# A change to a kernel

A Trainium2 kernel in raw Bass. Each change is traced through the code before it is run; then its result is given, and at the end why.

## The inputs

From the reference program:

~~~python
kernel_name = 'mk_sandwich_d1_jaxref_r4_2120cc'
_drawn_inputs = setup_inputs
def setup_inputs(seed: int=0):
    np.random.seed(seed)
    _w = jnp.asarray
    def _L0_attn_setup():
        import jax, jax.numpy as jnp
        import numpy as np
        DIM = 512
        HIDDEN = 1024
        BATCH = 4
        SEQ = 512
        key = jax.random.key(seed)
        ks = jax.random.split(key, 4)
        scale_in = 1.0 / np.sqrt(DIM)
        scale_out = 1.0 / np.sqrt(HIDDEN)
        return {'x': jax.random.normal(ks[0], (BATCH, SEQ, DIM), dtype=jnp.float32), 'W_in': jax.random.normal(ks[1], (HIDDEN, DIM), dtype=jnp.float32) * scale_in, 'b_in': jnp.zeros((HIDDEN,), dtype=jnp.float32), 'W_out': jax.random.normal(ks[2], (DIM, HIDDEN), dtype=jnp.float32) * scale_out, 'b_out': jnp.zeros((DIM,), dtype=jnp.float32), 'gamma': jnp.ones((HIDDEN,), dtype=jnp.float32), 'beta': jnp.zeros((HIDDEN,), dtype=jnp.float32)}
    _L0_attn_in = _L0_attn_setup()
    def _L0_ffn_setup():
        import jax, jax.numpy as jnp
        import numpy as np
        B, S, H, I = (1, 64, 512, 1536)
        def _quantized_matmul(x, w, scale):
            wq = w.astype(jnp.float8_e4m3fn).astype(x.dtype)
            y = jnp.einsum('bsi,io->bso', x, wq)
            return y * scale
        key = jax.random.key(seed)
        ks = jax.random.split(key, 7)
        return {'x': jax.random.normal(ks[0], (B, S, H), dtype=jnp.float32), 'gate_w': jax.random.normal(ks[1], (H, I), dtype=jnp.float32) * 0.02, 'up_w': jax.random.normal(ks[2], (H, I), dtype=jnp.float32) * 0.02, 'down_w': jax.random.normal(ks[3], (I, H), dtype=jnp.float32) * 0.02, 'gate_scale': jax.random.uniform(ks[4], (I,), dtype=jnp.float32, minval=0.5, maxval=1.5), 'up_scale': jax.random.uniform(ks[5], (I,), dtype=jnp.float32, minval=0.5, maxval=1.5), 'down_scale': jax.random.uniform(ks[6], (H,), dtype=jnp.float32, minval=0.5, maxval=1.5)}
    _L0_ffn_in = _L0_ffn_setup()
    _d = {'L0_attn_x': _L0_attn_in['x'], 'L0_attn_W_in': _L0_attn_in['W_in'], 'L0_attn_b_in': _L0_attn_in['b_in'], 'L0_attn_W_out': _L0_attn_in['W_out'], 'L0_attn_b_out': _L0_attn_in['b_out'], 'L0_attn_gamma': _L0_attn_in['gamma'], 'L0_attn_beta': _L0_attn_in['beta'], 'L0_ffn_gate_w': _L0_ffn_in['gate_w'], 'L0_ffn_up_w': _L0_ffn_in['up_w'], 'L0_ffn_down_w': _L0_ffn_in['down_w'], 'L0_ffn_gate_scale': _L0_ffn_in['gate_scale'], 'L0_ffn_up_scale': _L0_ffn_in['up_scale'], 'L0_ffn_down_scale': _L0_ffn_in['down_scale']}
    _x0 = _d['L0_attn_x']
    _d['L0_attn_x'] = jax.random.normal(jax.random.fold_in(jax.random.key(seed), 1), (2, 1024, 512), dtype=_x0.dtype)
    del _x0
    return _d
def setup_inputs(seed=0):
    import zlib
    import numpy as np
    out = dict(_drawn_inputs(seed))
    spreads = {'L0_attn_b_in': (0.0, 0.1),
     'L0_attn_b_out': (0.0, 0.1),
     'L0_attn_gamma': (1.0, 0.2),
     'L0_attn_beta': (0.0, 0.1)}
    factors = {}
    for name, (base, spread) in spreads.items():
        noise = np.random.default_rng([zlib.crc32(name.encode()), seed]).standard_normal(out[name].shape)
        drawn = base * np.exp(spread * noise) if base else spread * noise
        out[name] = jnp.asarray(drawn.astype(out[name].dtype))
    for name, factor in factors.items():
        out[name] = (out[name] * factor).astype(out[name].dtype)
    return out
~~~

## The kernel

This version passes the check below. Parts that the changes do not touch are left out, as marked.

~~~python
from contextlib import ExitStack
import concourse.bass as bass
from concourse import mybir
P = 128
F32 = mybir.dt.float32
F32R = mybir.dt.float32r
I32 = mybir.dt.int32
ALU = mybir.AluOpType
ACT = mybir.ActivationFunctionType
AX_X = mybir.AxisListType.X
LN_EPS = 1e-5
EXPONENT_BITS = 0x7F800000
LEAST_NORMAL = 2.0 ** -6
ROUNDING_CONSTANT = 1.5 * 2.0 ** 20
E4M3FN_OVERFLOW = 464.0
HUGE = 1e38
class Queue:
    def __init__(self):
        self.items = {"sync": [], "tensor": [], "vector": [], "scalar": [], "gpsimd": []}
        self.added = 0
    def add(self, engine, slot, emit, rank=1):
        self.added += 1
        self.items[engine].append((slot, rank, self.added, emit))
    def emit(self, engine, eng, n):
        for _, _, _, emit in sorted(self.items[engine], key=lambda item: item[:3]):
            emit(eng, n)
        take_out(eng)
TAKEN = {}
def take(eng, sem, count=1):
    seen = TAKEN.get(sem.name, (0, sem))[0] + count
    TAKEN[sem.name] = (seen, sem)
    eng.wait_ge(sem, seen)
def take_out_one(eng):
    if TAKEN:
        seen, sem = TAKEN.pop(next(iter(TAKEN)))
        eng.sem_inc(sem, -seen)
def take_out(eng):
    while TAKEN:
        take_out_one(eng)
def pass_on(eng, sem):
    eng.sem_inc(sem, 1)
def recurrent_sandwich_kernel(nc, x, w_in_t, w_out_t, b_in, beta, gamma, b_out, gate_w, up_w, down_w,
                              gate_scale, up_scale, down_scale, identity, out):
    batch, seq, dim = x.shape
    hidden = w_in_t.shape[1]
    inner = gate_w.shape[1]
    KD = dim // P
    KH = hidden // P
    KI = inner // P
    T = 128
    NB = seq // T
    CH = KH * batch
    TOK = batch * T
    SLICES = 4
    TS = T // SLICES
    HALF = dim // 2
# ... lines 57 to 59 left out
    with ExitStack() as ctx:
        def sb(name, shape, dt=F32):
            return ctx.enter_context(nc.sbuf_tensor(name, shape, dt))
        def ps(name, shape):
            return ctx.enter_context(nc.psum_tensor(name, shape, F32))
        def sem(name):
            return ctx.enter_context(nc.semaphore(name))
        w_in_sb = sb("w_in_sb", [P, KD, hidden])
        w_out_sb = sb("w_out_sb", [P, KH, dim])
        gate_q = sb("gate_q", [P, KD, inner], F32R)
        up_q = sb("up_q", [P, KD, inner], F32R)
# ... lines 71 to 76 left out
        gate_scale_cols = sb("gate_scale_cols", [P, KI])
        up_scale_sb = sb("up_scale_sb", [P, KI])
# ... lines 79 to 81 left out
        RAW = 3
# ... lines 83 to 92 left out
        NP = len(pieces)
# ... lines 94 to 98 left out
        pairs = sb("pairs", [P, T, CH, 2])
        states = sb("states", [P, CH, T])
        x_res = sb("x_res", [P, batch, dim])
# ... lines 102 to 104 left out
        x1_hi = sb("x1_hi", [P, KD, TOK], F32R)
        x1_lo = sb("x1_lo", [P, KD, TOK], F32R)
        NF = 3
        sigm = sb("sigm", [P, NF, TOK])
        gated = sb("gated", [P, NF, TOK])
        fused = sb("fused", [P, NF, TOK])
        fused_hi = sb("fused_hi", [P, NF, TOK], F32R)
        fused_lo = sb("fused_lo", [P, NF, TOK], F32R)
# ... lines 113 to 119 left out
        NG = 3
        gate_up = [ps(f"gate_up{i}", [P, 2, TOK]) for i in range(NG)]
# ... lines 122 to 127 left out
        s_raw_free = [sem(f"s_raw_free{i}") for i in range(RAW)]
        s_piece_ready = sem("s_piece_ready")
        s_converted = {who: sem(f"s_converted_by_{who}") for who in ("gpsimd", "vector")}
        s_pool_self = sem("s_pool_self")
        s_self = {w: sem(f"s_self_{w}") for w in ("x", "y", "r", "z", "fused", "pieces", "rounding", "setup")}
# ... lines 133 to 135 left out
        s_guarded = sem("s_guarded")
# ... lines 137 to 154 left out
        s_wide_free = [sem(f"s_wide_free{i}") for i in range(4)]
        s_gate_up_free = [sem(f"s_gate_up_free{i}") for i in range(NG)]
        s_y_psum = sem("s_y_psum")
        s_x_res = sem("s_x_res")
        s_x_res_free = sem("s_x_res_free")
        s_y_norm = sem("s_y_norm")
        s_x1 = sem("s_x1")
        s_x1_norm = sem("s_x1_norm")
# ... lines 163 to 165 left out
        s_x1_split = sem("s_x1_split")
        s_x1_split_free = sem("s_x1_split_free")
        s_gate_up = sem("s_gate_up")
        s_sigm = sem("s_sigm")
        s_fused = sem("s_fused")
        s_fused_free = sem("s_fused_free")
        s_fused_split = sem("s_fused_split")
        s_fused_split_free = sem("s_fused_split_free")
        s_z_psum = sem("s_z_psum")
        s_z_norm = sem("s_z_norm")
        s_out_ready = sem("s_out_ready")
# ... lines 177 to 180 left out
                def halves(eng, n, half=half):
                    eng.bn_stats(stats[w][:, b, half, :], src[:, b, half * HALF:(half + 1) * HALF]).then_inc(
                        s_self[w], 1)
                q.add("vector", halves_at[half], halves)
            def aggregate(eng, n):
                take(eng, s_self[w], 2)
                eng.bn_aggr(mean_var[w][:, b, :], stats[w][:, b, :, :].rearrange("p h s -> p (h s)")).then_inc(
                    s_mv[w], 1)
            q.add("vector", whole_at, aggregate)
            def root(eng, n):
                take(eng, s_mv[w])
                eng.tensor_scalar(var_eps[w][:, b:b + 1], mean_var[w][:, b, 1:2], LN_EPS, 1.0, ALU.add,
                                  ALU.mult).then_inc(s_pool_self, 1)
                take(eng, s_pool_self)
                eng.tensor_tensor(rstd[w][:, b:b + 1], var_eps[w][:, b:b + 1], minus_half[:, 0:1],
                                  ALU.pow).then_inc(s_rstd[w], 1)
            q.add("gpsimd", whole_at, root)
        def ln_apply(eng, w, dst, src, b):
            take(eng, s_rstd[w])
            return eng.tensor_scalar(dst[:, b, :], src[:, b, :], mean_var[w][:, b, 0:1], rstd[w][:, b:b + 1],
                                     ALU.subtract, ALU.mult)
        def setup(q):
            def loads(eng, n):
                eng.dma_start(x_in[:, :, :], x_blocks[0]).then_inc(s_x_in, 16)
                eng.dma_start(ident[:, :], identity).then_inc(s_ident_in, 16)
                eng.dma_start(cols[:, 0, :], b_in).then_inc(s_small_in, 16)
                eng.dma_start(cols[:, 1, :], beta).then_inc(s_small_in, 16)
                eng.dma_start(cols[:, 2, :], gamma).then_inc(s_small_in, 16)
                eng.dma_start(gate_scale_cols[:, :], gate_scale).then_inc(s_const_in, 16)
                eng.dma_start(up_scale_sb[:, :], up_scale).then_inc(s_const_in, 16)
                eng.dma_start(w_in_sb[:, :, :], w_in_t.rearrange("(k p) h -> p k h", p=P)).then_inc(s_w_in_in, 16)
            q.add("sync", 0, loads)
            def late_loads(eng, n):
                eng.dma_start(b_out_rows[:, :], b_out.to_broadcast([P, dim])).then_inc(s_const_in, 16)
                eng.dma_start(down_scale_rows[:, :], down_scale.to_broadcast([P, dim])).then_inc(s_const_in, 16)
                eng.dma_start(w_out_sb[:, :, :], w_out_t.rearrange("(k p) d -> p k d", p=P)).then_inc(s_w_out_in, 16)
            q.add("sync", 1, late_loads)
            def first_vector(eng, n):
                eng.memset(warm[:, :], 0.0).then_inc(s_warm, 1)
                eng.memset(factors[:, :, :], 0.0).then_inc(s_self["setup"], 1)
                eng.memset(pairs[:, 0, :, :], 0.0).then_inc(s_self["setup"], 1)
                take(eng, s_self["setup"], 2)
                pass_on(eng, s_setup)
            q.add("vector", 0, first_vector)
            def first_pool(eng, n):
                eng.memset(minus_half[:, :], -0.5).then_inc(s_pool_self, 1)
                take(eng, s_pool_self)
                take(eng, s_setup)
            q.add("gpsimd", 0, first_pool)
            def small_vector(eng, n):
                take(eng, s_small_in, 48)
                eng.tensor_tensor(u_bias[:, :], cols[:, 0, :], cols[:, 1, :], ALU.add).then_inc(s_self["setup"], 1)
                for b in range(batch):
                    eng.tensor_copy(factors[:, b:CH:batch, 1], cols[:, 2, :]).then_inc(s_self["setup"], 1)
                take(eng, s_self["setup"], 1 + batch)
                pass_on(eng, s_scale_ready)
            q.add("vector", 3, small_vector)
            def warm_up(eng, n):
                take(eng, s_warm)
                eng.activation(warm[:, 0:1], warm[:, 1:2], ACT.Sigmoid)
                take(eng, s_scale_ready)
            q.add("scalar", 0, warm_up)
        def by_pool(i):
            return i % 3 != 2
        GATE_UP_PIECES = NP - KI
        LAST_POOL_GATE_UP = max(i for i in range(GATE_UP_PIECES) if by_pool(i))
        assert not by_pool(GATE_UP_PIECES - 1) and not by_pool(NP - 1)
        def convert(q, i, slot):
            src, dst = pieces[i]
            r = i % RAW
            on_pool = by_pool(i)
            def load(eng, n):
                take(eng, s_raw_free[r])
                eng.dma_start(raw[:, r, :], src).then_inc(s_raw_in[r], 16)
            q.add("sync", slot, load)
            def binade(eng, n):
                take(eng, s_raw_in[r], 16)
                eng.tensor_scalar(rounder[:, r, :].bitcast(I32), raw[:, r, :].bitcast(I32), EXPONENT_BITS, None,
                                  ALU.bitwise_and).then_inc(s_self["pieces"], 1)
            q.add("vector", slot, binade)
            def peak(eng, n):
                eng.tensor_reduce(peaks[:, i:i + 1], raw[:, r, :], AX_X, ALU.max,
                                  apply_absolute_value=True).then_inc(s_self["pieces"], 1)
            q.add("vector", slot + 1, peak)
            def constant(eng, n):
                take(eng, s_self["pieces"], 2)
                eng.tensor_scalar(rounder[:, r, :], rounder[:, r, :], LEAST_NORMAL, ROUNDING_CONSTANT, ALU.max,
                                  ALU.mult).then_inc(s_piece_ready if on_pool else s_self["rounding"], 1)
            q.add("vector", slot + 2, constant)
            def add_constant(eng, n):
                me = s_pool_self if on_pool else s_self["rounding"]
                take(eng, s_piece_ready if on_pool else s_self["rounding"])
                eng.tensor_tensor(raw[:, r, :], raw[:, r, :], rounder[:, r, :], ALU.add).then_inc(me, 1)
            def take_off(eng, n):
                me = s_pool_self if on_pool else s_self["rounding"]
                take(eng, me)
                eng.tensor_tensor(dst, raw[:, r, :], rounder[:, r, :], ALU.subtract).then_inc(me, 1)
            def report(eng, n):
                take(eng, s_pool_self if on_pool else s_self["rounding"])
                if i < NP - RAW:
                    pass_on(eng, s_raw_free[r])
                if i == LAST_POOL_GATE_UP or i >= GATE_UP_PIECES:
                    pass_on(eng, s_converted["gpsimd" if on_pool else "vector"])
            who = "gpsimd" if on_pool else "vector"
            q.add(who, slot + 3, add_constant)
            q.add(who, slot + (3 if on_pool else 4), take_off)
            q.add(who, slot + (3 if on_pool else 5), report)
        def guard_weights(q, slot, first, end, poisoned):
            def steps(eng, n):
                def step(ins):
                    ins.then_inc(s_self["setup"], 1)
                    take(eng, s_self["setup"])
                step(eng.tensor_reduce(guard[:, 0:1], peaks[:, first:end], AX_X, ALU.max))
                step(eng.tensor_scalar(guard[:, 1:2], guard[:, 0:1], E4M3FN_OVERFLOW, E4M3FN_OVERFLOW, ALU.max,
                                       ALU.subtract))
                step(eng.tensor_scalar(guard[:, 2:3], guard[:, 1:2], HUGE, HUGE, ALU.mult, ALU.mult))
                step(eng.tensor_scalar(guard[:, 3:4], guard[:, 2:3], 0.0, None, ALU.mult))
                step(eng.tensor_tensor(poisoned, poisoned.bitcast(F32), guard[:, 3:4], ALU.add))
                pass_on(eng, s_guarded)
            q.add("vector", slot, steps)
        def before(q, at, load_next, first=False):
            for b in range(batch):
                if b == 0:
                    def arrived(eng, n):
                        take(eng, s_x_in, 16)
# ... lines 306 to 308 left out
                def norm(eng, n, b=b):
                    ln_apply(eng, "x", x_in, x_in, b).then_inc(s_x_norm, 1)
                q.add("vector", at["x_norm"][b], norm)
            if load_next is not None:
                def load(eng, n):
                    take(eng, s_x_in_free)
                    if isinstance(n, int):
                        src = x_blocks[load_next(n)]
                    else:
                        src = x_blocks[bass.ds(load_next(n), 1)].rearrange("o t b d -> (o t) b d")
                    eng.dma_start(x_in[:, :, :], src).then_inc(s_x_in, 16)
                q.add("sync", at["t1_copy"][-1], load)
            for b in range(batch):
                bank = gate_up[b][:, :, :].rearrange("p v t -> p (v t)")
                def transposes(eng, n, b=b, bank=bank):
                    if first and b == 0:
                        take(eng, s_ident_in, 16)
                    take(eng, s_x_norm)
                    take(eng, s_gate_up_free[b])
                    for k in range(KD):
                        ins = eng.transpose(bank[:, k * P:(k + 1) * P], x_in[:, b, k * P:(k + 1) * P],
                                            ident[:, :])
                    ins.then_inc(s_t1, 1)
                q.add("tensor", at["t1"], transposes)
                for half in range(2):
                    def copy(eng, n, b=b, bank=bank, half=half):
                        if half == 0:
                            take(eng, s_t1)
                            if b == 0:
                                take(eng, s_x_norm_t_free)
                            if b == batch - 1:
                                pass_on(eng, s_x_in_free)
                        ks = slice(half * KD // 2, (half + 1) * KD // 2)
                        ins = eng.copy(x_norm_t[:, ks, b * P:(b + 1) * P],
                                       bank[:, half * HALF:(half + 1) * HALF].rearrange("p (k t) -> p k t", t=P))
                        if half == 1:
                            ins.then_inc(s_x_norm_t, 1)
                    q.add("scalar", at["t1_copy"][2 * b + half], copy)
            for m in range(KH // 2):
                bank = m % 2
                def project(eng, n, m=m, bank=bank):
# ... lines 350 to 356 left out
                    for jj in range(2):
                        j = 2 * m + jj
                        for k in range(KD):
                            ins = eng.matmul(wide[bank][:, jj * TOK:(jj + 1) * TOK],
                                             w_in_sb[:, k, j * P:(j + 1) * P], x_norm_t[:, k, :],
                                             start=(k == 0), stop=(k == KD - 1))
                    ins.then_inc(s_u_psum, 1)
                q.add("tensor", at["u"][m], project)
                for jj in range(2):
                    def add_bias(eng, n, m=m, bank=bank, jj=jj):
# ... lines 367 to 376 left out
                        if jj == 1:
                            ins.then_inc(s_wide_free[bank] if m < KH // 2 - 1 else s_u_rows, 1)
                    q.add("scalar", at["u_copy"][m] + jj, add_bias)
            def relay_u(eng, n):
                take(eng, s_u_rows)
                pass_on(eng, s_wide_free[(KH // 2 - 1) % 2])
            q.add("gpsimd", at["pairs"], relay_u)
        def place_u(q, slot, s):
            def place(eng, n):
                ts = slice(s * TS, (s + 1) * TS)
                ins = eng.tensor_scalar(pairs[:, ts, :, 1].rearrange("p t c -> p c t"), u_rows[:, :, ts], 0.0, 1.0,
                                          ALU.add, ALU.mult)
                if s < SLICES - 1:
                    ins.then_inc(s_pairs_u, 1)
                else:
                    ins.then_inc(s_pool_self, 1)
                    take(eng, s_pool_self)
                    pass_on(eng, s_pairs_u)
                    pass_on(eng, s_u_rows_free)
            q.add("gpsimd", slot, place)
        def recurrence(q):
            for t in range(T):
                def pre_activation(eng, n, t=t):
                    if t:
                        take(eng, s_state)
                    if t % TS == 0:
                        if t:
                            pass_on(eng, s_slice_done)
                        take(eng, s_pairs_u)
                    eng.tensor_tensor_scan(preact[:, t % 2, :, :].rearrange("p c k -> p (c k)"),
                                           factors[:, :, :].rearrange("p c k -> p (c k)"),
                                           pairs[:, t, :, :].rearrange("p c k -> p (c k)"), 0.0, ALU.mult,
                                           ALU.add).then_inc(s_preact, 1)
                    take_out_one(eng)
                q.add("vector", t, pre_activation, rank=-2)
                def state(eng, n, t=t):
                    if t % TS == 0:
                        take(eng, s_slice_copied)
                    take(eng, s_preact)
                    eng.activation(pairs[:, (t + 1) % T, :, 0], preact[:, t % 2, :, 1], ACT.Tanh).then_inc(s_state, 1)
                    take_out_one(eng)
                q.add("scalar", t, state, rank=-1)
            def end_vector(eng, n):
                take(eng, s_state)
                pass_on(eng, s_slice_done)
            q.add("vector", T, end_vector, rank=2)
        def copy_states(q, slot, s):
            def collect(eng, n):
                take(eng, s_slice_done)
                if s == 0:
                    take(eng, s_states_free)
                first, last = s * TS + 1, (s + 1) * TS + 1
                end = min(last, T)
                ins = eng.tensor_scalar(states[:, :, first - 1:end - 1],
                                        pairs[:, first:end, :, 0].rearrange("p t c -> p c t"), 0.0, 1.0, ALU.add,
                                        ALU.mult)
                if last > T:
                    ins = eng.tensor_scalar(states[:, :, T - 1:T],
                                            pairs[:, 0:1, :, 0].rearrange("p t c -> p c t"), 0.0, 1.0, ALU.add,
                                            ALU.mult)
                    ins.then_inc(s_pool_self, 1)
                    take(eng, s_pool_self)
                    pass_on(eng, s_states)
                    pass_on(eng, s_slice_copied)
                else:
                    ins.then_inc(s_slice_copied, 1)
            q.add("gpsimd", slot, collect)
        LAG = 2
        def down_chunk(q, i, slot, first=False):
            f = i % NF
            def products(eng, n):
                take(eng, s_fused_split)
                if first:
                    take(eng, s_converted["gpsimd" if by_pool(GATE_UP_PIECES + i) else "vector"])
                    if i == KI - 1:
                        take(eng, s_guarded)
                for b in range(batch):
                    if i == 0:
                        take(eng, s_wide_free[2 + b])
                    for part in (fused_hi, fused_lo):
                        ins = eng.matmul(wide[2 + b][:, :], part[:, f, b * P:(b + 1) * P], down_q[:, i, :],
                                         start=(i == 0 and part is fused_hi),
                                         stop=(i == KI - 1 and part is fused_lo))
                    if i == KI - 1:
                        ins.then_inc(s_z_psum, 1)
                if i < KI - 1:
                    ins.then_inc(s_fused_split_free, 1)
            q.add("tensor", slot, products)
        def after(q, at, first=False):
            def load_residual(eng, n):
                take(eng, s_x_res_free)
                if isinstance(n, int):
                    src = x_blocks[n - 1]
                else:
                    src = x_blocks[bass.ds(n - 1, 1)].rearrange("o t b d -> (o t) b d")
                eng.dma_start(x_res[:, :, :], src).then_inc(s_x_res, 16)
            q.add("sync", 0, load_residual)
            for b in range(batch):
                def project(eng, n, b=b):
                    if b == 0:
                        if first:
                            take(eng, s_w_out_in, 16)
                        take(eng, s_states)
                    take(eng, s_wide_free[b])
                    for j in range(KH):
                        ins = eng.matmul(wide[b][:, :], states[:, j * batch + b, :], w_out_sb[:, j, :],
                                         start=(j == 0), stop=(j == KH - 1))
                    ins.then_inc(s_y_psum, 1)
                q.add("tensor", at["y"][b], project)
                for half in range(2):
                    def add_bias(eng, n, b=b, half=half):
                        hs = slice(half * HALF, (half + 1) * HALF)
                        if half == 0:
                            take(eng, s_y_psum)
                            if b == batch - 1:
                                pass_on(eng, s_states_free)
                        eng.tensor_tensor(y[:, b, hs], wide[b][:, hs], b_out_rows[:, hs],
                                          ALU.add).then_inc(s_self["y"], 1)
                    q.add("vector", at["y_copy"][b] + half, add_bias)
                def free_bank(eng, n, b=b):
                    take(eng, s_self["y"], 2)
                    pass_on(eng, s_wide_free[b])
# ... lines 499 to 501 left out
                def norm(eng, n, b=b):
                    ln_apply(eng, "y", y, y, b).then_inc(s_y_norm, 1)
                q.add("vector", at["y_norm"][b], norm)
                def residual(eng, n, b=b):
                    take(eng, s_y_norm)
                    if b == 0:
                        take(eng, s_x_res, 16)
                    eng.tensor_tensor(x_res[:, b, :], y[:, b, :], x_res[:, b, :], ALU.add).then_inc(s_x1, 1)
                q.add("gpsimd", at["y_norm"][b], residual)
                def arrived(eng, n, b=b):
                    take(eng, s_x1)
# ... lines 513 to 515 left out
                def norm2(eng, n, b=b):
                    take(eng, s_x1_norm_free)
                    ln_apply(eng, "r", x1_norm, x_res, b).then_inc(s_x1_norm, 1)
# ... lines 519 to 521 left out
                def transposes(eng, n, b=b, bank=bank):
                    take(eng, s_x1_norm)
                    take(eng, s_wide_free[bank])
                    for k in range(KD):
                        ins = eng.transpose(wide[bank][:, k * P:(k + 1) * P], x1_norm[:, b, k * P:(k + 1) * P],
                                            ident[:, :])
                    ins.then_inc(s_t2, 1)
                q.add("tensor", t2, transposes)
                for half in range(2):
                    ks = slice(half * KD // 2, (half + 1) * KD // 2)
                    def high(eng, n, b=b, bank=bank, half=half, ks=ks):
                        if half == 0:
                            take(eng, s_t2)
                            pass_on(eng, s_x1_norm_free)
                            if b == 0:
                                take(eng, s_x1_split_free)
                        eng.copy(x1_hi[:, ks, b * P:(b + 1) * P],
                                 wide[bank][:, half * HALF:(half + 1) * HALF].rearrange("p (k t) -> p k t", t=P)
                                 ).then_inc(s_x1_hi, 1)
                    q.add("scalar", at["t2_high"][b] + half, high)
                for half in range(2):
                    ks = slice(half * KD // 2, (half + 1) * KD // 2)
                    def low(eng, n, b=b, bank=bank, half=half, ks=ks):
                        if half == 0:
                            take(eng, s_x1_hi, 2)
                        ins = eng.tensor_tensor(
                            x1_lo[:, ks, b * P:(b + 1) * P],
                            wide[bank][:, half * HALF:(half + 1) * HALF].rearrange("p (k t) -> p k t", t=P),
                            x1_hi[:, ks, b * P:(b + 1) * P].bitcast(F32), ALU.subtract)
                        if half == 1:
                            ins.then_inc(s_x1_split, 1)
                    q.add("vector", at["t2_high"][b] + 2 + half, low)
            def keep(eng, n):
                eng.tensor_scalar(x1[:, :, :].rearrange("p b d -> p (b d)"),
                                  x_res[:, :, :].rearrange("p b d -> p (b d)"), 0.0, 1.0, ALU.add,
                                  ALU.mult).then_inc(s_pool_self, 1)
                take(eng, s_pool_self)
                pass_on(eng, s_x_res_free)
            q.add("gpsimd", at["keep"], keep)
            def gate_up_chunk(i):
                g = i % NG
                slot = at["ffn"] + 3.65 * i + 1.82 * max(0, i - LAG)
                def products(eng, n):
                    if i == 0:
                        take(eng, s_x1_split, batch)
                        for b in range(batch):
                            pass_on(eng, s_wide_free[2 + b])
                        if first:
                            take(eng, s_guarded)
                            take(eng, s_converted["gpsimd"])
                    take(eng, s_gate_up_free[g])
                    for v, w_q in enumerate((gate_q, up_q)):
                        for k in range(KD):
                            for part in (x1_hi, x1_lo):
                                ins = eng.matmul(gate_up[g][:, v, :], w_q[:, k, i * P:(i + 1) * P], part[:, k, :],
                                                 start=(k == 0 and part is x1_hi),
                                                 stop=(k == KD - 1 and part is x1_lo))
                    ins.then_inc(s_gate_up, 1)
                q.add("tensor", slot, products)
                f = i % NF
                def sigmoid(eng, n):
                    take(eng, s_gate_up)
                    if i == KI - 1:
                        pass_on(eng, s_x1_split_free)
                    eng.activation(sigm[:, f, :], gate_up[g][:, 0, :], ACT.Sigmoid,
                                   scale=gate_scale_cols[:, i:i + 1]).then_inc(s_sigm, 1)
                q.add("scalar", int(slot + 4.5), sigmoid)
                def silu(eng, n):
                    take(eng, s_sigm)
                    eng.scalar_tensor_tensor(out=gated[:, f, :], in0=gate_up[g][:, 0, :],
                                             scalar=gate_scale_cols[:, i:i + 1], in1=sigm[:, f, :], op0=ALU.mult,
                                             op1=ALU.mult).then_inc(s_self["fused"], 1)
                q.add("vector", int(slot + 6), silu)
                def times_up(eng, n):
                    take(eng, s_self["fused"])
                    take(eng, s_fused_free)
                    eng.scalar_tensor_tensor(out=fused[:, f, :], in0=gate_up[g][:, 1, :],
                                             scalar=up_scale_sb[:, i:i + 1], in1=gated[:, f, :], op0=ALU.mult,
                                             op1=ALU.mult).then_inc(s_fused, 1)
                q.add("vector", int(slot + 7), times_up)
                def split(eng, n):
                    take(eng, s_fused)
                    pass_on(eng, s_gate_up_free[g])
                    take(eng, s_fused_split_free)
                    eng.tensor_scalar(fused_hi[:, f, :], fused[:, f, :], 0.0, 1.0, ALU.add,
                                      ALU.mult).then_inc(s_pool_self, 1)
                    take(eng, s_pool_self)
                    eng.tensor_tensor(fused_lo[:, f, :], fused[:, f, :], fused_hi[:, f, :].bitcast(F32),
                                      ALU.subtract).then_inc(s_pool_self, 1)
                    take(eng, s_pool_self)
                    pass_on(eng, s_fused_free)
                    pass_on(eng, s_fused_split)
                q.add("gpsimd", int(slot + 7), split)
                return slot
            for i in range(KI):
                slot = gate_up_chunk(i)
                if i >= LAG:
                    down_chunk(q, i - LAG, slot + 3.6, first)
            for i in range(KI - LAG, KI):
                down_chunk(q, i, slot + 6, first)
        def tail(q, at, last=False):
            for b in range(batch):
                c = at["z_copy"][b]
                for half in range(2):
                    def rescale(eng, n, b=b, half=half):
                        hs = slice(half * HALF, (half + 1) * HALF)
                        if half == 0 and b == 0:
                            take(eng, s_out_stored, 16)
                        if half == 0:
                            take(eng, s_z_psum)
                            if b == batch - 1:
                                pass_on(eng, s_fused_split_free)
                        eng.tensor_tensor(z[:, b, hs], wide[2 + b][:, hs], down_scale_rows[:, hs],
                                          ALU.mult).then_inc(s_self["z"], 1)
                    q.add("vector", c + half, rescale)
                def free_bank(eng, n, b=b):
                    take(eng, s_self["z"], 2)
                    pass_on(eng, s_wide_free[2 + b])
                q.add("vector", c + 2, free_bank)
                ln_stats(q, at["z_halves"][b], at["z_whole"][b], "z", z, b)
                def norm(eng, n, b=b):
                    ln_apply(eng, "z", z, z, b).then_inc(s_z_norm, 1)
                q.add("vector", at["z_norm"][b], norm)
                def residual(eng, n, b=b):
                    take(eng, s_z_norm)
                    ins = eng.tensor_tensor(z[:, b, :], z[:, b, :], x1[:, b, :], ALU.add)
                    if b == batch - 1:
                        ins.then_inc(s_out_ready, 1)
                q.add("gpsimd", at["z_norm"][b], residual)
            def store(eng, n):
                take(eng, s_out_ready)
                if isinstance(n, int):
                    dst = out_blocks[n - 2]
                else:
                    dst = out_blocks[bass.ds(n - 2, 1)].rearrange("o t b d -> (o t) b d")
                eng.dma_start(dst, z[:, :, :]).then_inc(s_last_stored if last else s_out_stored, 16)
            q.add("sync", at["z_norm"][-1] + 1, store)
        AT_BEFORE = {"x_halves": ((0, 1), (2, 3)), "x_whole": (4, 4), "x_norm": (11, 12), "t1": 14,
                     "t1_copy": (20, 21, 22, 23), "u": (38, 45, 52, 61), "u_copy": (45, 53, 61, 69), "pairs": 71}
        AT_AFTER = {"y": (0, 16), "y_copy": (20, 38), "y_norm": (26, 45), "r": (28, 49), "r_norm": (34, 55),
                    "t2": (51, 60), "t2_high": (54, 63), "ffn": 68, "keep": 80}
        AT_TAIL = {"z_copy": (24, 26), "z_halves": ((30, 31), (32, 33)), "z_whole": (35, 35),
                   "z_norm": (41, 42)}
        START_BEFORE = {"x_halves": ((0, 1), (2, 3)), "x_whole": (4, 4), "x_norm": (11, 12), "t1": 20,
                        "t1_copy": (22, 23, 24, 25), "u": (26, 34, 42, 50), "u_copy": (34, 42, 50, 58), "pairs": 60}
        def period(n, scan, next_block, last_block, finished, load_next=None, pieces_at=None):
            q = Queue()
            if last_block:
                copy_states(q, 0, SLICES - 1)
            if scan:
                place_u(q, 0, SLICES - 1)
                recurrence(q)
                for s in range(SLICES - 1):
                    copy_states(q, (40, 66, 97)[s], s)
            if finished:
                tail(q, AT_TAIL, last=(n == NB + 1))
            if next_block:
                before(q, AT_BEFORE, load_next)
                for s in range(SLICES - 1):
                    place_u(q, (72, 73, 98)[s], s)
            if last_block:
                after(q, AT_AFTER, first=(n == 1))
            if pieces_at:
                for i, slot in pieces_at:
                    convert(q, i, slot)
            return q
        start = Queue()
        setup(start)
        before(start, START_BEFORE, lambda n: 1, first=True)
        for s in range(SLICES - 1):
            place_u(start, START_BEFORE["pairs"], s)
        EARLY = 10
# ... lines 694 to 699 left out
        second = period(1, True, True, True, False, lambda n: n + 2)
        second.add("vector", 0, lambda eng, n: take(eng, s_const_in, 64), rank=-3)
        guard_weights(second, 18, 0, GATE_UP_PIECES, up_q[:, KD - 1, inner - 1:inner])
        for i in range(KI):
            convert(second, GATE_UP_PIECES + i, 3 * i if i < KI // 2 else 58 + 5 * (i - KI // 2))
        guard_weights(second, 100, GATE_UP_PIECES, NP, down_q[:, KI - 1, dim - 1:dim])
        periods.append((second, 1, 1))
        periods.append((period(2, True, True, True, True, lambda n: n + 2), 2, NB - 4))
        periods.append((period(NB - 2, True, True, True, True), NB - 2, 1))
        periods.append((period(NB - 1, True, False, True, True), NB - 1, 1))
        periods.append((period(NB, False, False, True, True), NB, 1))
        periods.append((period(NB + 1, False, False, False, True), NB + 1, 1))
        def run(name, eng):
            for q, n, turns in periods:
                if turns == 1:
                    q.emit(name, eng, n)
                else:
                    with eng.Fori(n, n + turns) as turn:
                        q.emit(name, eng, turn)
        block = ctx.enter_context(nc.Block())
        @block.sync
        def _(eng):
            for s in s_raw_free + [s_x_res_free]:
                eng.sem_inc(s, 1)
            run("sync", eng)
            eng.wait_ge(s_last_stored, 16)
        @block.tensor
        def _(eng):
            for s in s_wide_free + s_gate_up_free:
                eng.sem_inc(s, 1)
            run("tensor", eng)
        @block.vector
        def _(eng):
            for s, count in ((s_x1_norm_free, batch), (s_fused_free, NF), (s_out_stored, 16)):
                eng.sem_inc(s, count)
            run("vector", eng)
        @block.scalar
        def _(eng):
            for s, count in ((s_x_norm_t_free, 1), (s_u_rows_free, 1), (s_x1_split_free, 1),
                             (s_slice_copied, SLICES)):
                eng.sem_inc(s, count)
            run("scalar", eng)
        @block.gpsimd
        def _(eng):
            for s, count in ((s_states_free, 1), (s_fused_split_free, NF)):
                eng.sem_inc(s, count)
            run("gpsimd", eng)
def kernel(**inputs):
# ... lines 748 to 752 left out
    def columns(v):
        return _np.ascontiguousarray(v.reshape(-1, P).T)
# ... lines 755 to 772 left out
    args = [nc.dram_tensor(name, v.shape, _mybir.dt.from_np(v.dtype), kind="ExternalInput").ap()
            for name, v in arrays.items()]
    shape = a["L0_attn_x"].shape
    args.append(nc.dram_tensor("out", shape, _mybir.dt.float32, kind="ExternalOutput").ap())
# ... lines 777 to 780 left out
~~~

## The check

Each version is built for the chip and then run in the instruction-level simulator with its race detector on. The run must end, and the outputs must be finite and agree with the reference within bounds. A version can fail by a data race, a semaphore race, a deadlock, NaN or inf, wrong values, a read of memory that it has not written, or a refusal by the build. The simulator fills memory that was never written with NaN and refuses most reads of bytes that still belong to an earlier tile.

## Change 1, to the kernel above

~~~diff
--- before.py
+++ after.py
@@ -441,15 +441,15 @@
                 else:
                     ins.then_inc(s_slice_copied, 1)
             q.add("gpsimd", slot, collect)
-        LAG = 2
+        LAG = 3
+        GATE_UP_SLOTS = 3.75
+        DOWN_SLOTS = 1.87
         def down_chunk(q, i, slot, first=False):
             f = i % NF
             def products(eng, n):
                 take(eng, s_fused_split)
                 if first:
                     take(eng, s_converted["gpsimd" if by_pool(GATE_UP_PIECES + i) else "vector"])
-                    if i == KI - 1:
-                        take(eng, s_guarded)
                 for b in range(batch):
                     if i == 0:
                         take(eng, s_wide_free[2 + b])
@@ -462,6 +462,82 @@
                 if i < KI - 1:
                     ins.then_inc(s_fused_split_free, 1)
             q.add("tensor", slot, products)
+        def gate_up_products(q, i, slot, first=False):
+            g = i % NG
+            def products(eng, n):
+                if i == 0:
+                    take(eng, s_x1_split, batch)
+                    for b in range(batch):
+                        pass_on(eng, s_wide_free[2 + b])
+                    if first:
+                        take(eng, s_guarded)
+                        take(eng, s_converted["gpsimd"])
+                take(eng, s_gate_up_free[g])
+                for v, w_q in enumerate((gate_q, up_q)):
+                    for k in range(KD):
+                        for part in (x1_hi, x1_lo):
+                            ins = eng.matmul(gate_up[g][:, v, :], w_q[:, k, i * P:(i + 1) * P], part[:, k, :],
+                                             start=(k == 0 and part is x1_hi),
+                                             stop=(k == KD - 1 and part is x1_lo))
+                ins.then_inc(s_gate_up, 1)
+            q.add("tensor", slot, products)
+        def gate_up_use(q, i, sigmoid_at, silu_at, up_at, split_at):
+            g = i % NG
+            f = i % NF
+            def sigmoid(eng, n):
+                take(eng, s_gate_up)
+                if i == KI - 1:
+                    pass_on(eng, s_x1_split_free)
+                eng.activation(sigm[:, f, :], gate_up[g][:, 0, :], ACT.Sigmoid,
+                               scale=gate_scale_cols[:, i:i + 1]).then_inc(s_sigm, 1)
+            q.add("scalar", sigmoid_at, sigmoid)
+            def silu(eng, n):
+                take(eng, s_sigm)
+                eng.scalar_tensor_tensor(out=gated[:, f, :], in0=gate_up[g][:, 0, :],
+                                         scalar=gate_scale_cols[:, i:i + 1], in1=sigm[:, f, :], op0=ALU.mult,
+                                         op1=ALU.mult).then_inc(s_self["fused"], 1)
+            q.add("vector", silu_at, silu)
+            def times_up(eng, n):
+                take(eng, s_self["fused"])
+                take(eng, s_fused_free)
+                eng.scalar_tensor_tensor(out=fused[:, f, :], in0=gate_up[g][:, 1, :],
+                                         scalar=up_scale_sb[:, i:i + 1], in1=gated[:, f, :], op0=ALU.mult,
+                                         op1=ALU.mult).then_inc(s_fused, 1)
+            q.add("vector", up_at, times_up)
+            def split(eng, n):
+                take(eng, s_fused)
+                pass_on(eng, s_gate_up_free[g])
+                take(eng, s_fused_split_free)
+                eng.tensor_scalar(fused_hi[:, f, :], fused[:, f, :], 0.0, 1.0, ALU.add,
+                                  ALU.mult).then_inc(s_pool_self, 1)
+                take(eng, s_pool_self)
+                eng.tensor_tensor(fused_lo[:, f, :], fused[:, f, :], fused_hi[:, f, :].bitcast(F32),
+                                  ALU.subtract).then_inc(s_pool_self, 1)
+                take(eng, s_pool_self)
+                pass_on(eng, s_fused_free)
+                pass_on(eng, s_fused_split)
+            q.add("gpsimd", split_at, split)
+        CHUNKS_IN_TIME = KI - 1
+        DOWN_IN_TIME = CHUNKS_IN_TIME - LAG
+        def ffn(q, at, whole, first=False):
+            chunks = KI if whole else CHUNKS_IN_TIME
+            for i in range(chunks):
+                slot = at["ffn"] + GATE_UP_SLOTS * i + DOWN_SLOTS * max(0, i - LAG)
+                gate_up_products(q, i, slot, first)
+                if i >= LAG:
+                    down_chunk(q, i - LAG, slot + GATE_UP_SLOTS, first)
+                if whole or i < CHUNKS_IN_TIME - 1:
+                    c = int(slot + 4.7)
+                    gate_up_use(q, i, c, c + 2, c + 3, c + 3)
+            if whole:
+                for i in range(KI - LAG, KI):
+                    down_chunk(q, i, slot + 6)
+        def ffn_rest(q, at):
+            gate_up_products(q, KI - 1, -2)
+            gate_up_use(q, KI - 2, *at["next_to_last"])
+            gate_up_use(q, KI - 1, *at["last"])
+            for i in range(DOWN_IN_TIME, KI):
+                down_chunk(q, i, -1 if i < KI - 2 else at["down"])
         def after(q, at, first=False):
             def load_residual(eng, n):
                 take(eng, s_x_res_free)
@@ -558,67 +634,6 @@
                 take(eng, s_pool_self)
                 pass_on(eng, s_x_res_free)
             q.add("gpsimd", at["keep"], keep)
-            def gate_up_chunk(i):
-                g = i % NG
-                slot = at["ffn"] + 3.65 * i + 1.82 * max(0, i - LAG)
-                def products(eng, n):
-                    if i == 0:
-                        take(eng, s_x1_split, batch)
-                        for b in range(batch):
-                            pass_on(eng, s_wide_free[2 + b])
-                        if first:
-                            take(eng, s_guarded)
-                            take(eng, s_converted["gpsimd"])
-                    take(eng, s_gate_up_free[g])
-                    for v, w_q in enumerate((gate_q, up_q)):
-                        for k in range(KD):
-                            for part in (x1_hi, x1_lo):
-                                ins = eng.matmul(gate_up[g][:, v, :], w_q[:, k, i * P:(i + 1) * P], part[:, k, :],
-                                                 start=(k == 0 and part is x1_hi),
-                                                 stop=(k == KD - 1 and part is x1_lo))
-                    ins.then_inc(s_gate_up, 1)
-                q.add("tensor", slot, products)
-                f = i % NF
-                def sigmoid(eng, n):
-                    take(eng, s_gate_up)
-                    if i == KI - 1:
-                        pass_on(eng, s_x1_split_free)
-                    eng.activation(sigm[:, f, :], gate_up[g][:, 0, :], ACT.Sigmoid,
-                                   scale=gate_scale_cols[:, i:i + 1]).then_inc(s_sigm, 1)
-                q.add("scalar", int(slot + 4.5), sigmoid)
-                def silu(eng, n):
-                    take(eng, s_sigm)
-                    eng.scalar_tensor_tensor(out=gated[:, f, :], in0=gate_up[g][:, 0, :],
-                                             scalar=gate_scale_cols[:, i:i + 1], in1=sigm[:, f, :], op0=ALU.mult,
-                                             op1=ALU.mult).then_inc(s_self["fused"], 1)
-                q.add("vector", int(slot + 6), silu)
-                def times_up(eng, n):
-                    take(eng, s_self["fused"])
-                    take(eng, s_fused_free)
-                    eng.scalar_tensor_tensor(out=fused[:, f, :], in0=gate_up[g][:, 1, :],
-                                             scalar=up_scale_sb[:, i:i + 1], in1=gated[:, f, :], op0=ALU.mult,
-                                             op1=ALU.mult).then_inc(s_fused, 1)
-                q.add("vector", int(slot + 7), times_up)
-                def split(eng, n):
-                    take(eng, s_fused)
-                    pass_on(eng, s_gate_up_free[g])
-                    take(eng, s_fused_split_free)
-                    eng.tensor_scalar(fused_hi[:, f, :], fused[:, f, :], 0.0, 1.0, ALU.add,
-                                      ALU.mult).then_inc(s_pool_self, 1)
-                    take(eng, s_pool_self)
-                    eng.tensor_tensor(fused_lo[:, f, :], fused[:, f, :], fused_hi[:, f, :].bitcast(F32),
-                                      ALU.subtract).then_inc(s_pool_self, 1)
-                    take(eng, s_pool_self)
-                    pass_on(eng, s_fused_free)
-                    pass_on(eng, s_fused_split)
-                q.add("gpsimd", int(slot + 7), split)
-                return slot
-            for i in range(KI):
-                slot = gate_up_chunk(i)
-                if i >= LAG:
-                    down_chunk(q, i - LAG, slot + 3.6, first)
-            for i in range(KI - LAG, KI):
-                down_chunk(q, i, slot + 6, first)
         def tail(q, at, last=False):
             for b in range(batch):
                 c = at["z_copy"][b]
@@ -646,7 +661,9 @@
                     take(eng, s_z_norm)
                     ins = eng.tensor_tensor(z[:, b, :], z[:, b, :], x1[:, b, :], ALU.add)
                     if b == batch - 1:
-                        ins.then_inc(s_out_ready, 1)
+                        ins.then_inc(s_pool_self, 1)
+                        take(eng, s_pool_self)
+                        pass_on(eng, s_out_ready)
                 q.add("gpsimd", at["z_norm"][b], residual)
             def store(eng, n):
                 take(eng, s_out_ready)
@@ -656,12 +673,13 @@
                     dst = out_blocks[bass.ds(n - 2, 1)].rearrange("o t b d -> (o t) b d")
                 eng.dma_start(dst, z[:, :, :]).then_inc(s_last_stored if last else s_out_stored, 16)
             q.add("sync", at["z_norm"][-1] + 1, store)
-        AT_BEFORE = {"x_halves": ((0, 1), (2, 3)), "x_whole": (4, 4), "x_norm": (11, 12), "t1": 14,
-                     "t1_copy": (20, 21, 22, 23), "u": (38, 45, 52, 61), "u_copy": (45, 53, 61, 69), "pairs": 71}
-        AT_AFTER = {"y": (0, 16), "y_copy": (20, 38), "y_norm": (26, 45), "r": (28, 49), "r_norm": (34, 55),
-                    "t2": (51, 60), "t2_high": (54, 63), "ffn": 68, "keep": 80}
-        AT_TAIL = {"z_copy": (24, 26), "z_halves": ((30, 31), (32, 33)), "z_whole": (35, 35),
-                   "z_norm": (41, 42)}
+        AT_BEFORE = {"x_halves": ((3, 4), (5, 8)), "x_whole": (9, 9), "x_norm": (14, 15), "t1": 23,
+                     "t1_copy": (25, 26, 27, 28), "u": (43, 50, 58, 66), "u_copy": (51, 59, 67, 74), "pairs": 75}
+        AT_REST = {"next_to_last": (0, 1, 2, 2), "last": (4, 6, 7, 7), "down": 24}
+        AT_AFTER = {"y": (0, 28), "y_copy": (23, 44), "y_norm": (30, 52), "r": (34, 55), "r_norm": (42, 61),
+                    "t2": (57, 65), "t2_high": (60, 68), "ffn": 73, "keep": 65}
+        AT_TAIL = {"z_copy": (28, 32), "z_halves": ((37, 38), (39, 40)), "z_whole": (41, 41),
+                   "z_norm": (58, 59)}
         START_BEFORE = {"x_halves": ((0, 1), (2, 3)), "x_whole": (4, 4), "x_norm": (11, 12), "t1": 20,
                         "t1_copy": (22, 23, 24, 25), "u": (26, 34, 42, 50), "u_copy": (34, 42, 50, 58), "pairs": 60}
         def period(n, scan, next_block, last_block, finished, load_next=None, pieces_at=None):
@@ -672,15 +690,18 @@
                 place_u(q, 0, SLICES - 1)
                 recurrence(q)
                 for s in range(SLICES - 1):
-                    copy_states(q, (40, 66, 97)[s], s)
+                    copy_states(q, (46, 74, 97)[s], s)
+            if finished and n <= NB:
+                ffn_rest(q, AT_REST)
             if finished:
                 tail(q, AT_TAIL, last=(n == NB + 1))
             if next_block:
                 before(q, AT_BEFORE, load_next)
                 for s in range(SLICES - 1):
-                    place_u(q, (72, 73, 98)[s], s)
+                    place_u(q, (75, 76, 98)[s], s)
             if last_block:
                 after(q, AT_AFTER, first=(n == 1))
+                ffn(q, AT_AFTER, whole=not scan, first=(n == 1))
             if pieces_at:
                 for i, slot in pieces_at:
                     convert(q, i, slot)
@@ -703,6 +724,11 @@
         for i in range(KI):
             convert(second, GATE_UP_PIECES + i, 3 * i if i < KI // 2 else 58 + 5 * (i - KI // 2))
         guard_weights(second, 100, GATE_UP_PIECES, NP, down_q[:, KI - 1, dim - 1:dim])
+        def last_weights(eng, n):
+            for i in range(DOWN_IN_TIME, KI):
+                take(eng, s_converted["gpsimd" if by_pool(GATE_UP_PIECES + i) else "vector"])
+            take(eng, s_guarded)
+        second.add("tensor", T, last_weights)
         periods.append((second, 1, 1))
         periods.append((period(2, True, True, True, True, lambda n: n + 2), 2, NB - 4))
         periods.append((period(NB - 2, True, True, True, True), NB - 2, 1))
~~~

### Trace

1. The hunks in order.
 - `LAG` goes from 2 to 3 and slot constants are added. `down_chunk` loses `take(eng, s_guarded)` at i = 11.
 - New `gate_up_products`, `gate_up_use`, `ffn` and `ffn_rest` touch `gate_up[g]`, `sigm`, `gated`, `fused`, `fused_hi/lo` and their semaphores. The old `gate_up_chunk` is removed.
 - The tail `residual` now signals `s_pool_self`, takes it, then passes on `s_out_ready`.
 - The slot tables move. `keep` goes from 80 to 65, `ffn` from 68 to 73, `z_norm` from 41/42 to 58/59, and `r_norm` from 34/55 to 42/61.
 - `period` adds `ffn_rest` and `ffn`. `last_weights` is added on tensor at slot 128.

2. Shapes: batch 2, KD 4, KH 8, KI 12, T 128, NB 8. Then CHUNKS_IN_TIME = 11 and DOWN_IN_TIME = 8. A scan period emits products 0..10, uses 0..9 and downs 0..7. `ffn_rest` emits product 11, uses 10 and 11, and downs 8..11. It runs in periods 2..8, for the blocks begun in 1..7. Period 8 has scan False, so `whole` gives all 12, and period 9 skips the rest. Every chunk occurs exactly once per block.

3. Do the `gate_up` banks balance? Product 11 (g = 2) waits for split 8, which belongs to the previous period. Chunk 10 leaves bank 1 held across the boundary; split 10 at gpsimd slot 2 frees it. The `t1` transposes at 23 take `s_gate_up_free[0]` and `[1]`, so bank 1 waits for that split. Bank 0 was freed by split 9. The release after `t1` lies in lines left out and is not guessed at.

4. Can LAG 3 deadlock on `s_fused_split_free`, which starts at 3? Split i needs down i-3. Tensor issues product i, then down i-3, and product i needs only split i-3 to have passed its bank on, after split i-4 has finished with down i-7. Across the boundary, split 10 needs down 7 (previous period), split 11 needs down 8 (slot -1), and down 11 at 24 needs split 11 (gpsimd slot 7). This chain advances. Vector's release for chunk 11 comes before `free_bank`, which precedes `t2` and the next down 0, so those increments keep their order.

5. Weights: with `first`, downs 0..7 take their own conversions. `last_weights` takes the conversions for 8..11 and the second `s_guarded`, before downs 8..11 of period 2. The waits removed from `down_chunk` for i = 11 are thereby replaced.

6. `x1_hi/lo`: sigmoid 11 now runs at scalar slot 4 and passes on `s_x1_split_free` after `take(eng, s_gate_up)`. `high` at 60 takes it. The initial 1 serves period 1, so no overwrite occurs while tensor reads.

7. PSUM `wide[2+b]`: down 11 is at tensor 24, rescale at vector 28 and 32, `free_bank` at 30 and 34. The transposes at 57 and 65 take `s_wide_free[bank]`; the line setting `bank` is left out, though product 0 returns `s_wide_free[2 + b]`. The printed slots give no cycle: `y` b=1 at tensor 28 is read by vector at 44, and `u` m=1 comes at 50.

8. `x1`: the tail residuals read it at gpsimd 58/59 and `keep` writes it at 65. Could `keep` overwrite early? The new `take(eng, s_pool_self)` waits for the last residual. The Trainium skill's GPSIMD page says each Q7 core serves its own 16 partitions in turn, so the earlier residual is also behind each core's later one. This closes.

9. `keep` also reads `x_res`, which gpsimd wrote at 30 and 52. The vector's `take(eng, s_x1)` precedes its "r" statistics, and `root` takes `s_mv["r"]`. The exact slots of that `ln_stats` call are left out, but they must lie before `norm2` at 61 for `s_rstd["r"]` to be met. Gpsimd therefore has the ordering for its own read and for `norm2` b=0.

10. Who else reads `x_res`? `ln_apply(eng, "r", x1_norm, x_res, b)` on vector, with b=1 at slot 61. `keep` ends with `pass_on(eng, s_x_res_free)`, and `load_residual` takes only that before `eng.dma_start(x_res[:, :, :], src)`. The question is whether `s_x_res_free` still implies that `norm2` b=1 has finished.

11. In the old code split 0 stood at int(68 + 7) = 75, before `keep` at 80. Its `take(eng, s_fused)` came from `times_up`, issued on vector after `norm2`, whose result also fed tensor's transposes, x1 split and products. Completion of `norm2` was thus implied when gpsimd reached `keep`.

12. Now c = int(73 + 4.7) = 77 and split 0 is at 80, while `keep` is at 65. Gpsimd's last waits before 65 are `s_mv["r"]` for b=1, `s_z_norm` from vector slots 58/59 and its own `s_pool_self`. All the vector work behind them precedes slot 61. `copy_states` at 74 and `relay_u` and `place_u` from 75 come after. `norm2` signals only `s_x1_norm`, which tensor takes, and no printed line carries that to gpsimd before `keep`.

13. Could the sync queue supply the order? In steady period n it has `load_residual` at 0, the x load at 28 and the store at 60. The store takes `s_out_ready`, passed by gpsimd after slot 59, also before `norm2` b=1. The first sync item of period n+1 is `load_residual`, which needs just `s_x_res_free`. `Fori` is opened separately on each engine and no printed barrier joins them. Period 1 has extra waits through the raw loads, so the exposure is clearest from period 2 into period 3.

14. Concretely: vector reads `x_res[:, 1, :]` in period 2 at slot 61, and the period 3 DMA writes all of `x_res`. Both follow gpsimd's root, on separate branches: root → `norm2`, and root → `keep` → `s_x_res_free` → DMA. Nothing joins them. Vector may be held by the scan's wait on `s_state` while gpsimd runs ahead. Even if usual timing finishes the read first, no semaphore states it.

15. Weighing: chunk counts, banks, weights and `x1` close. The moved `keep` removes the ordering between vector's last `x_res` read and the next residual DMA. The forecast is a write-after-read data race on `x_res`, reported by the detector; wrong values would be only a possible consequence on some schedules.

Verdict before the run: it fails with a data race (chance of passing: 13 in 100).

### Result

The version failed with a data race.

~~~text
RaceCondition: Single-core race (core 0)
WRITE(x_res) without proper synchronization with prior op READ(x_res) which is DVE instruction #578, but this WRITE is only synchronized with DVE instructions through #575. The current op is SDMA packets on HWDGE queue of SP (qSPDynamicHW) engines 0,1,2,3,4,5,6,7,8,9,10,11,12,13,14,15 (#54 on engine 0).
Prior Instruction I-3587 : DVE TensorScalarPtr wait:S[s_rstd_r]>=1 out=[dt.float32@x1_norm_set+512:[[1024, 128], [1, 512]]] in=[dt.float32@x_res_set+512:[[1024, 128], [1, 512]], dt.float32@mean_var_r_set+2:[[4, 128], [1, 1]], dt.float32@rstd_r_set+1:[[2, 128], [1, 1]]] op0=AluOpType.subtract reverse0=False op1=AluOpType.mult reverse1=False apply_transpose=False is_tensor_scalar_addr=False is_scalar_tensor_tensor=False is_tensor_tensor_scan=False negate_second_output=False  update:S[s_x1_norm]++1
Current Instruction I-172 :  SP DMACopy out=[dt.float32@x_res_set:[[1024, 128], [512, 2], [1, 512]], R64[SP_bcreg0_lo:SP_bcreg0_hi]] in=[dt.float32@x_set:R[SP_tmp_170][[512, 128], [524288, 2], [1, 512]], R64[SP_bcreg0_lo:SP_bcreg0_hi]] queue=qSPDynamicHW mode=Copy oob_is_err=True cce_op=AluOpType.bypass single_packet=False ant_dge_precooked=True  update:S[s_x_res]+=16
~~~

## Trying a fix

Steps 10 to 14 found this. Prior instruction I-3587 is `norm2` b=1, DVE #578, reading `x_res` at +512; current I-172 is SP's `load_residual` DMA, synchronized only through #575. `"keep": 65` set it off. `keep` must follow split 0, gpsimd slot 80, whose `s_fused` wait covers `norm2`.

~~~diff
--- before.py
+++ after.py
@@ -678,5 +678,5 @@
         AT_REST = {"next_to_last": (0, 1, 2, 2), "last": (4, 6, 7, 7), "down": 24}
         AT_AFTER = {"y": (0, 28), "y_copy": (23, 44), "y_norm": (30, 52), "r": (34, 55), "r_norm": (42, 61),
-                    "t2": (57, 65), "t2_high": (60, 68), "ffn": 73, "keep": 65}
+                    "t2": (57, 65), "t2_high": (60, 68), "ffn": 73, "keep": 81}
         AT_TAIL = {"z_copy": (28, 32), "z_halves": ((37, 38), (39, 40)), "z_whole": (41, 41),
                    "z_norm": (58, 59)}
~~~

At slot 81 `keep` comes after split 0, whose `take(eng, s_fused)` waits for vector's `times_up`, issued after `norm2` b=1. `s_x_res_free` then carries that order to the DMA. Slot 80 would tie and put `keep` first, since it is added earlier; split 1 is at 84. No count changes, and the tail's reads of `x1` stay ahead. The remaining risk is a second fault in the carried chunks that this race hid. Chance of passing: 86 in 100.

The patched version passed the check.

The pass confirms, in the simulator, that `keep` at 81 closes the race and that no second fault was hidden; the patched version was not run on a chip. The patch cures the fault and gives up only the early place of `keep` in gpsimd's queue. "`keep` must follow split 0" is too strong: a direct semaphore path from a point after `norm2` would also order the DMA.

## Why change 1 failed

The rule comes from the code and the message: a write must be ordered after every earlier read of its bytes. Here the reader is vector and the writer is a DMA issued by sync, so the order has to come through semaphores. Before the change `keep` stood at slot 80, behind split 0 at 75. That split's `take(eng, s_fused)` depended on the gate/up products, hence on `s_x1_split`, the transposes and `norm2`.

A chip is exposed too: the engines and DMA are joined only by semaphores, so the load could overwrite rows still to be read. No run shown here tests whether data is actually corrupted.

The trace in hindsight. Steps 10 to 14 decided it, and they hold. The register-addressed source in the message fits the loop period that step 13 pointed to. Steps 3, 7, 9 and 12 lean partly on left-out lines (the release after `t1`, the choice of `bank`, the slots of the "r" statistics and of `norm2`). The patched version's pass settles, for the simulator, the doubts about banks, chunk counts and weight waits, since it changes only the slot of `keep`.

To carry over. When an item that frees a buffer is moved earlier in an engine's queue, list every reader of that buffer on other engines and check that a wait still standing before the free covers each one. Here split 0's wait had silently covered `norm2`.
